# A change to a kernel

A Trainium2 kernel in raw Bass. Each change is traced through the code before it is run; then its result is given, and at the end why.

## The inputs

The reference program's inputs, by name, type and shape:

~~~text
L0_attn_x: float32 [8, 512, 128]
L0_attn_Wq: float32 [128, 128]
L0_attn_bq: float32 [128]
L0_attn_Wk: float32 [128, 128]
L0_attn_bk: float32 [128]
L0_attn_Wv: float32 [128, 128]
L0_attn_bv: float32 [128]
L0_attn_Wo: float32 [128, 128]
L0_attn_bo: float32 [128]
L0_ffn_W1: float32 [8, 128, 512]
L0_ffn_b1: float32 [8, 512]
L0_ffn_W2: float32 [8, 512, 128]
L0_ffn_b2: float32 [8, 128]
L0_ffn_Wr: float32 [128, 8]
L0_ffn_br: float32 [8]
L1_attn_Wq: float32 [128, 128]
L1_attn_Wk: float32 [128, 128]
L1_attn_Wv: float32 [128, 128]
L1_attn_Wo: float32 [128, 128]
L1_ffn_router_w: float32 [16, 128]
L1_ffn_router_b: float32 [16]
L1_ffn_w1: float32 [16, 128, 512]
L1_ffn_b1: float32 [16, 512]
L1_ffn_w2: float32 [16, 512, 128]
L1_ffn_b2: float32 [16, 128]
~~~

## The kernel

This version passes the check below. Parts that the changes do not touch are left out, as marked.

~~~python
from contextlib import ExitStack
import concourse.bass as bass
import numpy as np
from concourse import mybir
ALU = mybir.AluOpType
ACT = mybir.ActivationFunctionType
F32 = mybir.dt.float32
BF16 = mybir.dt.bfloat16
I32 = mybir.dt.int32
U32 = mybir.dt.uint32
AX_X = mybir.AxisListType.X
P = 128
D = 128
BATCHES, SEQ = 8, 512
TOKENS = BATCHES * SEQ
NT = TOKENS // P
GT = SEQ // P
NG = NT // GT
HEADS = 16
HD = D // HEADS
DFF = 512
FC = DFF // P
LN_EPS = 1e-5
# ... lines 24 to 38 left out
PARTS = 3
PRODUCTS = PARTS * PARTS
QK_ROWS = PRODUCTS * HD
STACK = 96
M_ROW = QK_ROWS
HALF = 64
GROUPS = NG * 4
QK_RING = 4
# ... lines 47 to 49 left out
EARLY = 8
LATE = 16
# ... lines 52 to 55 left out
    at, out = 0, {}
# ... lines 57 to 95 left out
    at, out = 0, {}
# ... lines 97 to 100 left out
def build(nc, x_in, cst_in, w_in, ex0_in, ex1_in, out):
# ... lines 102 to 105 left out
    with ctx:
        def sb(name, shape, dt=F32):
            return ctx.enter_context(nc.sbuf_tensor(name, shape, dt))
        def sem(name):
            return ctx.enter_context(nc.semaphore(name))
# ... lines 111 to 113 left out
        BST = sb("BST", [P, NT, 6])
        LN = sb("LN", [P, 12, NT])
# ... lines 116 to 119 left out
        XT = sb("XT", [P, 2, SEQ])
        PS = ctx.enter_context(nc.psum_tensor("PS", [P, 8 * 512], F32))
        def bank(n, a=0, b=512):
            return PS[:, 512 * n + a:512 * n + b]
# ... lines 124 to 126 left out
        def wt(name):
            a, n = WL[name]
            return WT[:, a:a + n]
# ... lines 130 to 153 left out
        PL = cv([2, GT, E1])
# ... lines 155 to 172 left out
        WE = cv([RING, WROW])
# ... lines 174 to 180 left out
        cv.at = shared
        QS = cv([QK_RING, 4, SEQ], BF16)
        KS = cv([QK_RING, 4, SEQ], BF16)
# ... lines 184 to 191 left out
        OT = cv([SEQ])
        RD = cv([GT, 4])
        AO = cv([GT, D])
        AT = cv([SEQ])
        QF = cv([2, SEQ])
        QT = cv([2, SEQ])
        QR = cv([2, SEQ])
        QP = cv([PARTS, 2, SEQ], BF16)
        cv = Carver()
        LQM = cv([2, SEQ])
        LQE = cv([2, SEQ])
        LQF = cv([2, SEQ])
# ... lines 204 to 211 left out
        LAT = cv([2, SEQ])
# ... lines 213 to 215 left out
        BUFS = [nc.dram_tensor("dispatched0", (E0 * REGION + SPARE, ROW), F32).ap(),
                nc.dram_tensor("dispatched1", (E1 * REGION, ROW), F32).ap()]
        YK = nc.dram_tensor("expert_out", (PAIRS + SLOTS, D), F32).ap()
        QKD = nc.dram_tensor("qk_products", (BATCHES, 2, PRODUCTS, P, SEQ), BF16).ap()
        s_x = [sem(f"x_loaded{c}") for c in range(XCHUNKS)]
        s_cst, s_wt = sem("cst_loaded"), sem("weights_loaded")
        s_zero, s_cleared = sem("zeros_made"), sem("scratch_cleared")
        s_dve, s_pool_chain = sem("dve_step"), sem("pool_step")
        s_var, s_sd = sem("variance_ready"), sem("deviation_ready")
        s_xs, s_tr, s_xt = sem("xs_ready"), sem("xs_transposed"), sem("xt_ready")
# ... lines 226 to 233 left out
        s_slot, s_disp = sem("slots_ready"), sem("rows_dispatched")
# ... lines 235 to 241 left out
        s_comb = sem("group_combined")
        s_out = sem("out_stored")
        s_proj, s_rope, s_rot = sem("projected"), sem("rope_read"), sem("qk_roped")
        s_hi, s_r1, s_mid, s_lo = sem("hi_part"), sem("rest1"), sem("mid_part"), sem("lo_part")
        s_qd = sem("qk_parts_stored")
# ... lines 247 to 252 stand in the diff
        s_nmi = [sem(f"max_rows_in{r}") for r in range(QK_RING)]
        s_e, s_exp = sem("scores_done"), sem("exp_done")
        s_m, s_mr = sem("max_scores_done"), sem("max_done")
        s_nmf, s_nmp, s_nmt = sem("negmax_ready"), sem("negmax_transposed"), sem("negmax_copied")
# ... lines 257 to 265 left out
        def ffn_of(L):
            return sum(k in (FFN0, FFN1) for k in SUBLAYERS[:L])
# ... lines 268 to 291 left out
        def rows0(L):
            return NG * sum(not hidden_route(j) for j in range(L))
        def batch(n):
            return 0 <= n < NG
        class Chain:
# ... lines 297 to 302 left out
            def many(self, *all_ins):
                for ins in all_ins:
                    ins.then_inc(self.s, 1)
                self.n += len(all_ins)
                self.eng.wait_ge(self.s, self.n)
        @block.sync
        def _(sp):
            xs, n = x_in.rearrange("(t p) d -> p t d", p=P), NT // XCHUNKS
            for c in range(XCHUNKS):
                if c == 1:
                    sp.dma_start(CST[:, :], cst_in).then_inc(s_cst, 16)
                    sp.dma_start(WT[:, :], w_in).then_inc(s_wt, 16)
                sp.dma_start(X[:, n * c:n * c + n, :], xs[:, n * c:n * c + n, :]).then_inc(s_x[c], 16)
            sp.wait_ge(s_zero, 1)
            for e in range(E1):
                sp.dma_start(BUFS[1][e * REGION:e * REGION + CAPACITY, :].rearrange("(p r) c -> p r c", p=P),
                             ZERO[:, 0:1, :].to_broadcast((P, S1, ROW))).then_inc(s_cleared, 16)
# ... lines 320 to 322 left out
            def fetch(L, i, u):
                f = ffn_of(L)
                src = YK[0:PAIRS, :].rearrange("(k t p) c -> p k t c", k=2, p=P)
                if not (isinstance(i, int) and i == 0):
                    sp.wait_ge(s_comb, i * 2 + (f * NG + u - 1))
                for k in range(2):
                    sp.dma_start(YC[:, u, k], src[:, k, bass.ds(i * (2 * GT) + u * GT, GT), :])\
# ... lines 330 to 334 left out
            def moe(L):
                if L and fused(L):
                    fetches(L - 1)
                f = ffn_of(L)
                m, T0 = moe_of(f), TILES0[ffn_of(L)]
                S, tiles, ex = m["S"], m["tiles"], ex_in[SUBLAYERS[L] == FFN1]
                buf = BUFS[0 if S == S0 else 1]
                if S == S0:
                    sp.wait_ge(s_tiles, first_kind(f) + 1)
                    for e in range(E0):
                        end = sp.value_load(CNT[0:1, e:e + 1], min_val=e * REGION, max_val=e * REGION + TOKENS)
                        sp.dma_start(buf[bass.ds(end, S0 * P), :].rearrange("(p r) c -> p r c", p=P),
                                     ZERO[:, :, :]).then_inc(s_tails, 16)
                    sp.wait_ge(s_tails, 16 * E0 * (first_kind(f) + 1))
                if hidden_route(L):
                    for u in range(2):
                        sp.wait_ge(s_batch[u], 16 * 2 * GT * (NG // 2))
                else:
                    sp.wait_ge(s_disp, 16 * 2 * NT * sum(k in (FFN0, FFN1) and not hidden_route(j)
                                                         for j, k in enumerate(SUBLAYERS[:L + 1])))
                if f == 0:
                    sp.wait_ge(s_cleared, CLEARED)
                def load(i, c):
                    tau, r = i * RING + c, c % RING
                    if S == S0:
                        row = sp.value_load(TS[0:1, bass.ds(tau, 1)], min_val=0, max_val=E0 * REGION + SPARE - S0 * P)
                        e = sp.value_load(ET[0:1, bass.ds(tau, 1)], min_val=0, max_val=E0 - 1)
                    else:
                        row, e = tau * REGION, tau
                    if not (isinstance(i, int) and i == 0 and c < RING):
                        sp.wait_ge(s_yc, T0 + tau - (RING - 1))
                    sp.dma_start(XP[:, r, 0:S, :], buf[bass.ds(row, S * P), :]
                                 .rearrange("(j p) c -> p j c", p=P)).then_inc(s_xp[r], 16)
                    sp.dma_start(WE[:, r, :], ex[bass.ds(e, 1)].rearrange("o p n -> p (o n)"))\
# ... lines 369 to 377 left out
                for r in range(RING):
                    sp.wait_ge(s_yo[r], scattered0(f + 1, r))
                fetch(L, 0, 0)
                fetch(L, 0, 1)
# ... lines 382 to 394 stand in the diff
                    own = slice(4 * g * SEQ, 4 * (g + 1) * SEQ)
                    upper = slice((4 * g + 2) * SEQ, 4 * (g + 1) * SEQ)
                    if G >= HI_RING:
                        sp.wait_ge(s_m, 8 * (G - HI_RING) + 8)
                    if G >= QK_RING:
                        sp.wait_ge(s_e, 16 * (G - QK_RING) + 16)
                    sp.dma_start(QS[0:QK_ROWS, r].rearrange("r h t -> r (h t)"), q[:, own]).then_inc(s_st[r], 16)
                    sp.dma_start(KS[0:QK_ROWS, r].rearrange("r h t -> r (h t)"), k[:, own]).then_inc(s_st[r], 16)
                    sp.dma_start(QH[HALF:P, z].rearrange("r h t -> r (h t)"), q[0:HALF, upper]).then_inc(s_hi_in[z], 16)
                    sp.dma_start(KH[HALF:P, z].rearrange("r h t -> r (h t)"), k[0:HALF, upper]).then_inc(s_hi_in[z], 16)
                def max_rows(G):
                    r = G % QK_RING
                    sp.wait_ge(s_nmt, G + 1)
                    for k in range(2):
                        sp.dma_start(QS[M_ROW + k:M_ROW + k + 1, r].rearrange("o h (a t) -> o (h a) t", t=P),
                                     NMT[16 * k:16 * k + 16, :]).then_inc(s_nmi[r], 16)
                sp.wait_ge(s_fill, 2)
                for G in range(-EARLY, GROUPS):
                    b, g = G // 4, G % 4
                    if 0 <= G + 3 < GROUPS:
                        if g == 1:
                            sp.wait_ge(s_qd, STORES * (b + 2))
                        load(G + 3)
                    if 0 <= G + 1 < GROUPS:
# ... lines 419 to 425 stand in the diff
                    moe(L)
                elif kind == ATTN:
                    attention(L)
            L = len(SUBLAYERS) - 1
            res = out.rearrange("(t p) d -> p t d", p=P)
            def deliver(i, u):
                t0 = i * (2 * GT) + u * GT
                sp.wait_ge(s_comb, i * 2 + (NG * ffn_of(L) + u + 1))
                sp.dma_start(res[:, bass.ds(t0, GT), :], X[:, bass.ds(t0, GT), :]).then_inc(s_out, 16)
# ... lines 435 to 440 left out
            sp.wait_ge(s_out, 16 * NG)
        @block.gpsimd
        def _(pool):
            nc.gpsimd.memset(ZERO[:, :, :], 0.0).then_inc(s_zero, 1)
            chain = Chain(pool, s_pool_chain)
            def moe(L):
                f = ffn_of(L)
                m, T0 = moe_of(f), TILES0[ffn_of(L)]
                S, tiles = m["S"], m["tiles"]
# ... lines 450 to 452 left out
                for t in range(0 if hidden_route(L) else NT):
                    if t % GT == 0:
                        pool.wait_ge(s_row, NG * f + t // GT + 1)
                        pool.wait_ge(s_slot, NG * f + t // GT + 1)
# ... lines 457 to 462 stand in the diff
                    pool.nop(nofuse=True)
                    for s in range(S):
                        pool.indirect_dma_start(YK, bass.IndirectOffsetOnAxis(ap=ID[:, r, s:s + 1], axis=0),
                                                YS[:, r, s, :], None).then_inc(s_yo[r], 16)
                whole = tiles // RING
                for i in range(0, whole):
                    for c in range(RING):
                        scatter(i, c)
# ... lines 471 to 502 stand in the diff
                a = [LN[:, k, cols] for k in range(12)]
                chain.many(pool.tensor_tensor(a[2], me, mo, ALU.add),
                           pool.tensor_tensor(a[3], me, mo, ALU.subtract),
                           pool.tensor_tensor(a[4], m2e, m2o, ALU.add))
                chain.many(pool.tensor_scalar(a[0], a[2], 0.5, None, ALU.mult),
# ... lines 508 to 510 left out
                chain(pool.tensor_scalar(a[6], a[10], 1.0 / D, LN_EPS, ALU.mult, ALU.add))
# ... lines 512 to 516 left out
            def route_rows(L, r):
                f, u, t0 = ffn_of(L), r % 2, r * GT
                cols = slice(t0, t0 + GT)
                rows = XRB[:, u]
                pool.wait_ge(s_stats, r + 1)
                chain(deviation(cols))
                if r >= 2:
                    pool.wait_ge(s_batch[u], 16 * 2 * GT * (r // 2))
                for k in range(2):
                    pool.tensor_scalar(rows[:, k, :, D], cst("tokid")[:, cols], TAG * (f + 1) + k * TOKENS, None,
                                       ALU.add).then_inc(s_pool_chain, 1)
                    chain.n += 1
                for j in range(GT):
                    ins = pool.tensor_scalar(rows[:, 0, j, 0:D], X[:, t0 + j, :], MEAN[:, t0 + j:t0 + j + 1],
                                             RSTD[:, t0 + j:t0 + j + 1], ALU.subtract, ALU.mult)
# ... lines 532 to 534 left out
            def route_send(L, r):
                f, u, t0, E = ffn_of(L), r % 2, r * GT, E0
                cols = slice(t0, t0 + GT)
# ... lines 538 to 551 left out
                chain(pool.tensor_tensor(w, w, cst("region")[:, 0:E].unsqueeze(1).to_broadcast((P, GT, E)), ALU.add))
                chain(pool.tensor_tensor(PL[:, :, :, 0:E], OH[:, :, :, 0:E],
                                         w.unsqueeze(1).to_broadcast((P, 2, GT, E)), ALU.mult))
                chain(pool.tensor_tensor(PL[:, :, :, 8:12], PL[:, :, :, 0:4], PL[:, :, :, 4:8], ALU.add))
                chain(pool.tensor_tensor(PL[:, :, :, 12:14], PL[:, :, :, 8:10], PL[:, :, :, 10:12], ALU.add))
                chain(pool.tensor_tensor(R1[:, 9:11, cols].unsqueeze(3), PL[:, :, :, 12:13], PL[:, :, :, 13:14],
                                         ALU.add))
                pool.tensor_copy(SLOT[:, :, cols], R1[:, 9:11, cols]).then_inc(s_slot, 1)
# ... lines 560 to 571 left out
        def _(act):
            def deviation(L, i=None, u=0):
                if i is None and not fused(L) and not hidden_route(L):
                    act.wait_ge(s_var, dev0(L) + 1)
                    act.activation(LN[:, 7, :], LN[:, 6, :], ACT.Sqrt).then_inc(s_sd, 1)
                elif i is not None and fused(L):
                    act.wait_ge(s_var, i * 2 + (dev0(L) + u + 1))
                    cols = bass.ds(i * (2 * GT) + u * GT, GT)
                    act.activation(LN[:, 7, cols], LN[:, 6, cols], ACT.Sqrt).then_inc(s_sd, 1)
            def transposed_group(L, i, u):
                act.wait_ge(s_tr, i * 2 + (rows0(L) + u + 1))
                act.activation(XT[:, u, :], bank(u), ACT.Copy).then_inc(s_xt, 1)
            def moe(L):
                f = ffn_of(L)
                m, T0 = moe_of(f), TILES0[ffn_of(L)]
                S, tiles = m["S"], m["tiles"]
# ... lines 588 to 591 left out
                def rows(i, u, more=True):
                    transposed_group(L, i, u)
                    act.activation(XR[:, :, bass.ds(i * 2 * GT + u * GT, GT), 0:D],
                                   XS[:, u].unsqueeze(1).to_broadcast((P, 2, GT, D)), ACT.Copy)\
# ... lines 596 to 606 left out
                def gelus(i, c):
                    tau, r = i * RING + c, c % RING
                    for q in range(FC):
# ... lines 610 to 612 left out
                        act.activation(HT[:, c % PAIR, q, 0:S * P], hidden_chunk(S, q),
                                       func, bias=WE[:, r, 2 * DFF + q:2 * DFF + q + 1]).then_inc(s_g, 1)
# ... lines 615 to 619 left out
                        gelus(i, RING + c)
                for c in range(RING * (whole + 1), tiles):
                    gelus(0, c)
            def attention(L):
# ... lines 624 to 636 stand in the diff
                    act.activation(XT[:, 1, :], bank(7), ACT.Copy).then_inc(s_xt2, 1)
                def ranks(r):
                    act.wait_ge(s_rank, NG * ffn_of(L + 1) + r + 1)
                    act.activation(RKB[:, r % 2, :], bank(7, 0, GT * E0), ACT.Copy).then_inc(s_rk, 1)
# ... lines 641 to 646 left out
                def values(G):
# ... lines 648 to 650 left out
                    act.activation(OT[:, :], bank(6), ACT.Copy).then_inc(s_ot, 1)
                def negmax(G):
# ... lines 653 to 655 left out
                    act.activation(NMT[0:32, :], bank(7, 0, P)[0:32, :], ACT.Copy).then_inc(s_nmt, 1)
                def out_rows(b):
                    act.wait_ge(s_ap, b + 1)
                    act.activation(AT[:, :], bank(7), ACT.Copy).then_inc(s_at, 1)
                def step(G, j):
                    b, g = G // 4, G % 4
                    has_e = 0 <= G < GROUPS
                    if has_e:
                        exp(G, j, 0)
                    if j == 0 and g == 2 and batch(b - 1):
                        out_rows(b - 1)
                    if j == 1 and 0 <= G + 1 < GROUPS:
# ... lines 668 to 670 left out
                    if j == 0 and g == 0 and batch(b - 3):
                        ranks(b - 3)
                    if j == 3 and g == 2 and batch(b + 2):
                        front_rows(b + 2)
                    if has_e:
                        exp(G, j, 2)
                        exp(G, j, 3)
                    if j == 3 and 0 <= G - 1 < GROUPS:
# ... lines 679 to 689 stand in the diff
                deviation(L)
                def front(i, u):
                    n = i * 2 + (u + 1)
                    act.wait_ge(s_lq, n)
# ... lines 694 to 697 left out
                    act.activation(LV[:, u, :, 0:D],
                                   PS[:, 1024:2048].rearrange("p (a b) -> p a b", a=GT)[:, :, D:2 * D],
                                   ACT.Copy).then_inc(s_lv, 1)
# ... lines 701 to 703 left out
                def back(i, u):
                    n = i * 2 + (u + 1)
                    act.wait_ge(s_la, n)
                    act.activation(LAT[:, u], bank(7), ACT.Copy).then_inc(s_lat, 1)
# ... lines 708 to 723 left out
            for L, kind in enumerate(SUBLAYERS):
                if kind in (FFN0, FFN1):
                    moe(L)
                elif kind == ATTN:
# ... lines 728 to 731 left out
        def _(pe):
            pe.wait_ge(s_cst, 16)
            pe.wait_ge(s_wt, 16)
            def transpose_group(L, i, u):
                pe.wait_ge(s_xs, i * 2 + (rows0(L) + u + 1))
# ... lines 737 to 739 left out
            def moe(L):
                f = ffn_of(L)
                m, T0 = moe_of(f), TILES0[ffn_of(L)]
# ... lines 743 to 745 left out
                def logits(i, u):
                    pe.wait_ge(s_xt, i * 2 + (rows0(L) + u + 1))
# ... lines 748 to 786 left out
                def turn(i, c):
# ... lines 788 to 816 left out
                turn(0, 0)
                turn(0, 1)
                hidden(0, 0)
                whole = (tiles - 2) // RING
                def steps(i):
                    for c in range(1, RING + 1):
                        turn(i, c + 1)
# ... lines 824 to 828 left out
                for c in range(RING * whole + 1, tiles + 1):
                    if c + 1 < tiles:
                        turn(0, c + 1)
# ... lines 832 to 834 left out
            def attention(L):
                def turn_front(b):
                    pe.wait_ge(s_xs, rows0(L) + b + 1)
                    for a in range(GT):
                        mm = pe.transpose(bank(7, P * a, P * a + P), XS[:, b % 2, a, :], ident)
                    mm.then_inc(s_tr, 1)
                def project_front(b, n):
                    if n == 0:
                        pe.wait_ge(s_xt, rows0(L) + b + 1)
                    pe.matmul(bank(7), wt(("wq", "wqr", "wk", "wkr")[n]), XT[:, 0, :], start=True, stop=True)\
                      .then_inc(s_proj, 1)
                def values_front(b):
                    for a in range(GT):
                        mm = pe.matmul(bank(7, P * a, P * a + P), XT[:, 0, P * a:P * a + P], wt("wv"),
                                       start=True, stop=True)
                    mm.then_inc(s_proj, 1)
                def scores(G, j, k):
                    if G > 0 or j > 0 or k >= 2:
                        pe.wait_ge(s_exp, 16 * G + 4 * j + k - 1)
                    pe.matmul(bank(4 + k % 2), KS[0:STACK, G % QK_RING, j, P * k:P * k + P], QS[0:STACK, G % QK_RING, j, :],
                              start=True, stop=True).then_inc(s_e, 1)
# ... lines 856 to 861 stand in the diff
                              start=True, stop=True)
                    pe.matmul(bank(2 * w + 1), QH[HALF:P, z, head, P * a:P * a + P], KH[HALF:P, z, head, :],
                              start=True, stop=True).then_inc(s_m, 1)
                def weigh(G, k):
# ... lines 866 to 892 left out
                def project(b):
                    pe.wait_ge(s_at, b + 1)
                    for a in range(GT):
                        mm = pe.matmul(bank(7, P * a, P * a + P), AT[:, P * a:P * a + P], wt("wo"),
                                       start=True, stop=True)
                    mm.then_inc(s_op, 1)
                fr = ffn_of(L + 1)
# ... lines 900 to 904 left out
                def route_logits(r):
                    pe.wait_ge(s_xt2, r + 1)
                    for a in range(GT):
                        mm = pe.matmul(bank(7, E0 * a, E0 * a + E0), XT[:, 1, P * a:P * a + P], wt("r0"),
                                       start=True, stop=True)
                    mm.then_inc(s_lg, 1)
                def route_ranks(r):
# ... lines 912 to 914 left out
                    for a in range(GT - 1):
                        pe.matmul(bank(7, E0 * (a + 1), E0 * GT).rearrange("p (a b) -> p a b", b=E0), ones_bf[:, :],
                                  m_[:, E0 * a:E0 * a + E0].unsqueeze(1).to_broadcast((P, GT - 1 - a, E0)),
                                  start=False, stop=False)
                    pe.matmul(bank(7, 0, GT * E0).rearrange("p (a b) -> p a b", b=E0), ones_bf[:, :],
                              SUM[:, r % 2, 0:E0].unsqueeze(1).to_broadcast((P, GT, E0)), start=False, stop=True)\
                      .then_inc(s_rank, 1)
                def step(G, j, read):
                    b, g = G // 4, G % 4
                    has_e, has_m, has_w = 0 <= G < GROUPS, 0 <= G + AHEAD < GROUPS, 0 <= G - 1 < GROUPS
# ... lines 925 to 933 left out
                    if j == 1 and g == 0 and batch(b + 1):
                        pe.wait_ge(*read)
                        values_front(b + 1)
                        read = (s_va, b + 2)
                    if j == 2 and g == 1 and batch(b - 2):
                        pe.wait_ge(*read)
                        turn_rows(b - 2)
                        read = (s_xt2, b - 1)
                    if j == 0 and g == 2 and batch(b - 2):
                        pe.wait_ge(*read)
                        route_logits(b - 2)
                        read = (s_lgc, NG * fr + b - 1)
                    if j == 1 and g == 2 and batch(b - 1):
                        pe.wait_ge(*read)
# ... lines 948 to 955 stand in the diff
                        pe.wait_ge(*read)
                        project_front(b + 2, j)
                        read = (s_rope, 4 * (b + 2) + j + 1)
                    if has_e:
# ... lines 960 to 967 left out
                    if j == 0 and 0 <= G + 1 < GROUPS:
                        pe.wait_ge(*read)
                        negmax(G + 1)
                        read = (s_nmt, G + 2)
                    if j == 1 and 0 <= G - 2 < GROUPS:
                        pe.wait_ge(*read)
                        turn_values(G - 2)
                        read = (s_td, G - 1)
                    if j == 3 and g == 1 and batch(b - 1):
                        pe.wait_ge(*read)
                        turn_out(b - 1)
                        read = (s_at, b)
                    if j == 3 and g == 2 and batch(b + 2):
                        project_front(b + 2, 0)
                        read = (s_rope, 4 * (b + 2) + 1)
                    if j == 3 and g == 3 and batch(b - 2):
                        pe.wait_ge(*read)
# ... lines 985 to 992 stand in the diff
                KVb = PS[:, 1024:2048].rearrange("p (a b) -> p a b", a=GT)
                def f1(i, u):
                    transpose_group(L, i, u)
                def f2(i, u):
                    n = i * 2 + (u + 1)
                    pe.wait_ge(s_xt, n + rows0(L))
                    pe.matmul(bank(4), wt("lq"), XT[:, u, :], start=True, stop=True).then_inc(s_lq, 1)
                def f3(i, u):
# ... lines 1001 to 1004 left out
                    for j in range(GT):
                        mm = pe.matmul(KVb[:, j, :], XT[:, u, P * j:P * j + P], wt("lkv"), start=True, stop=True)
# ... lines 1007 to 1029 left out
                def b4(i, u):
                    n = i * 2 + (u + 1)
                    pe.wait_ge(s_lat, n)
                    for j in range(GT):
                        mm = pe.matmul(bank(7, P * j, P * j + P), LAT[:, u, P * j:P * j + P], wt("lo"),
# ... lines 1035 to 1072 left out
        def _(dve):
# ... lines 1074 to 1079 left out
            def variance(L, cols, steps):
# ... lines 1081 to 1089 left out
                dve.tensor_scalar(a[6], a[8], 1.0 / D, LN_EPS, ALU.mult, ALU.add).then_inc(s_var, 1)
# ... lines 1091 to 1102 left out
            def combine(L, i, u, steps):
# ... lines 1104 to 1106 left out
                for k in range(2):
# ... lines 1108 to 1114 left out
                    else:
                        ins.then_inc(s_comb, 1)
            def arrive(L, i, u, steps):
                if fused(L):
                    t0 = i * (2 * GT) + GT * u
                    if L:
                        combine(L - 1, i, u, steps)
                        dve.wait_ge(s_comb, i * 2 + (NG * ffn_of(L - 1) + u + 1))
# ... lines 1123 to 1129 left out
            def normalise(L, i, u, *waits):
                for s, n in waits:
                    dve.wait_ge(s, n)
                for j in range(GT):
                    t = i * (2 * GT) + (GT * u + j)
                    ins = dve.tensor_scalar(XS[:, u, j, :], X[:, bass.ds(t, 1), :].rearrange("p a b -> p (a b)"),
                                            MEAN[:, bass.ds(t, 1)], RSTD[:, bass.ds(t, 1)],
                                            ALU.subtract, ALU.mult)
                ins.then_inc(s_xs, 1)
            def moe(L):
# ... lines 1140 to 1239 left out
                dve.tensor_tensor(r[4], r[1], r[0], ALU.subtract).then_inc(s_gap, 1)
# ... lines 1241 to 1266 left out
                def tile_out(i, c, steps):
# ... lines 1268 to 1275 left out
                    steps(dve.scalar_tensor_tensor(out=a[1], in0=idf, scalar=tag, in1=trash,
                                                   op0=ALU.subtract, op1=ALU.subtract))
# ... lines 1278 to 1280 left out
                    dve.tensor_tensor(YS[:, r_, 0:S, :], PS[:, 3072:3072 + S * P].rearrange("p (a b) -> p a b", a=S),
                                      WE[:, r_, WROW - D:WROW].unsqueeze(1).to_broadcast((P, S, D)), ALU.add)\
# ... lines 1283 to 1298 left out
                if last or not fused(L + 1):
                    for i in range(0, NG // 2):
                        for u in range(2):
                            combine(L, i, u, chain)
                            if not last:
                                dve.wait_ge(s_comb, i * 2 + (NG * f + u + 1))
                                chain(group_stats(i * (2 * GT) + GT * u))
            def attention(L):
                rc, rs = cst("rope_c"), cst("rope_s")
                def combine_front(b, k):
                    f = ffn_of(L - 1)
                    if k == 0:
                        dve.wait_ge(s_yin[b % 2], 32 * (NG // 2 * f + b // 2 + 1))
                    for j in range(GT):
                        t = b * GT + j
                        ins = dve.scalar_tensor_tensor(out=X[:, t, :], in0=YC[:, b % 2, k, j, :],
                                                       scalar=GATE[:, k, t:t + 1], in1=X[:, t, :],
                                                       op0=ALU.mult, op1=ALU.add)
                    if k == 0:
                        chain(ins)
                    else:
                        ins.then_inc(s_comb, 1)
# ... lines 1321 to 1333 stand in the diff
                    dve.wait_ge(s_proj, 5 * b + 5)
                    if b >= V_RING:
                        dve.wait_ge(s_av, 4 * (b - V_RING) + 4)
                    dve.tensor_tensor(VA[:, t0:t0 + GT, :, 0:HD],
                                      bank(7).rearrange("p (t h d) -> p t h d", t=GT, h=HEADS),
                                      wt("bv").rearrange("p (h d) -> p h d", h=HEADS).unsqueeze(1)
                                      .to_broadcast((P, GT, HEADS, HD)), ALU.add).then_inc(s_va, 1)
# ... lines 1341 to 1347 left out
                def negmax(G):
# ... lines 1349 to 1354 left out
                    dve.scalar_tensor_tensor(out=NMF[:, 1, :], in0=mx, scalar=-1.0, in1=NMB[:, :],
                                             op0=ALU.mult, op1=ALU.subtract).then_inc(s_nmf, 1)
                def normalised(G):
# ... lines 1358 to 1360 left out
                    chain(dve.reciprocal(RD[:, :, :], sums[:, :, :, HD]))
                    if gg == 0 and G >= 4:
                        dve.wait_ge(s_ap, G // 4)
                    dve.tensor_tensor(AO.rearrange("p a (h d) -> p a h d", h=HEADS)[:, :, 4 * gg:4 * gg + 4, :],
                                      sums[:, :, :, 0:HD],
                                      RD.unsqueeze(3).to_broadcast((P, GT, 4, HD)), ALU.mult)\
                       .then_inc(s_td, 1)
                def residual(b):
# ... lines 1369 to 1373 left out
                    chain(dve.tensor_tensor(xb, xb, wt("bo").unsqueeze(1).to_broadcast((P, GT, D)), ALU.add))
                    group_stats(b * GT).then_inc(s_stats, 1)
                def choose(r, part):
                    E, u, n = E0, r % 2, NG * ffn_of(L + 1) + r + 1
                    cols = slice(r * GT, r * GT + GT)
# ... lines 1379 to 1381 left out
                    R = [R1[:, k, cols] for k in range(4)]
                    eoff = cst("eoff")[:, 0:E].unsqueeze(1).to_broadcast((P, GT, E))
                    def largest(k, scores):
                        chain(dve.tensor_reduce(R[k], scores, AX_X, ALU.max))
                        chain(dve.tensor_tensor(w[0], scores, R[k].unsqueeze(2).to_broadcast((P, GT, E)), ALU.is_equal))
                    def first(k):
                        chain(dve.tensor_tensor(w[1], w[0], eoff, ALU.mult))
                        chain(dve.tensor_reduce(R[2 + k], w[1], AX_X, ALU.min))
                        chain(dve.tensor_tensor(oh[k], eoff, R[2 + k].unsqueeze(2).to_broadcast((P, GT, E)),
                                                ALU.is_equal))
                    if part == 0:
                        dve.wait_ge(s_lg, n)
                        dve.tensor_tensor(lg, bank(7, 0, GT * E).rearrange("p (a b) -> p a b", a=GT),
                                          wt("rb0").rearrange("p (a b) -> p a b", a=GT), ALU.add).then_inc(s_lgc, 1)
# ... lines 1396 to 1409 left out
                def step(G, j):
                    b, g = G // 4, G % 4
                    has_m = 0 <= G + AHEAD < GROUPS
                    if j == 1 and g == 0 and batch(b + 1):
                        values_front(b + 1)
                    if j == 1 and g == 1 and batch(b + 2):
                        combine_front(b + 2, 1)
                    if j == 3 and g == 1 and batch(b + 2):
                        norm_front(b + 2)
                    if j == 1 and g == 2 and batch(b - 1):
                        residual(b - 1)
                    if j == 2 and g == 2 and batch(b - 2):
                        choose(b - 2, 1)
                    if g == 3 and batch(b + 2):
                        rope(b + 2, j)
                    if has_m:
                        maxima(G + AHEAD, j, 0)
                    if j == 1 and 0 <= G - 2 < GROUPS:
# ... lines 1428 to 1432 left out
                    if j == 1 and g == 0 and batch(b + 2):
                        combine_front(b + 2, 0)
                    if j == 3 and g == 1 and batch(b - 2):
                        choose(b - 2, 0)
                    if j == 0 and g == 3 and batch(b - 2):
                        choose(b - 2, 2)
                    if j == 2 and g == 3 and batch(b - 2):
                        choose(b - 2, 3)
# ... lines 1441 to 1447 stand in the diff
            def linear(L):
                KVb = PS[:, 1024:2048].rearrange("p (a b) -> p a b", a=GT)
                def f1(i, u):
                    if isinstance(i, int) and i == 0:
                        normalise(L, i, u)
                    else:
                        normalise(L, i, u, (s_tr, i * 2 + (rows0(L) + u - 1)))
# ... lines 1455 to 1474 left out
                def b2(i, u, steps):
# ... lines 1476 to 1479 left out
                    steps(dve.reciprocal(LRD[:, u], LDN[:, u]))
                    dve.tensor_tensor(LAO[:, u].rearrange("p a (h d) -> p a h d", h=HEADS),
                                      num[:, :, 0:D].rearrange("p a (h d) -> p a h d", h=HEADS),
                                      LRD[:, u].unsqueeze(3).to_broadcast((P, GT, HEADS, HD)), ALU.mult)\
# ... lines 1484 to 1519 left out
            dve.tensor_copy(before_bf[:, :], cst("before"))
# ... lines 1521 to 1530 left out
STORES = 16 * 2 * PARTS
# ... lines 1532 to 1578 left out
~~~

## The check

Each version is built for the chip and then run in the instruction-level simulator with its race detector on. The run must end, and the outputs must be finite and agree with the reference within bounds. A version can fail by a data race, a semaphore race, a deadlock, NaN or inf, wrong values, a read of memory that it has not written, or a refusal by the build. The simulator fills memory that was never written with NaN and refuses most reads of bytes that still belong to an earlier tile.

## Change 1, to the kernel above

~~~diff
--- before.py
+++ after.py
@@ -247,6 +247,9 @@
         s_st1, s_rs1 = sem("front_stats_ready"), sem("front_rstd_ready")
         s_xs2, s_tr2, s_xt2 = sem("batch_rows_ready"), sem("batch_rows_transposed"), sem("batch_rows_copied")
         s_av0 = sem("av_bank_cleared")
+        s_v0, s_d0 = sem("first_variance_ready"), sem("first_deviation_ready")
+        s_rot0, s_hi0, s_r10 = sem("first_half_roped"), sem("first_hi_half"), sem("first_rest1_half")
+        s_mid0, s_lo0 = sem("first_mid_half"), sem("first_lo_half")
         s_va, s_fill = sem("v_copied"), sem("stack_filled")
         s_st = [sem(f"stack_in{r}") for r in range(QK_RING)]
         s_hi_in = [sem(f"upper_stack_in{r}") for r in range(HI_RING)]
@@ -382,13 +385,24 @@
                 if L + 1 < len(SUBLAYERS) and not fused(L + 1):
                     fetches(L)
             def attention(L):
+                def store_queries(b, n):
+                    sp.dma_start(QKD[b, 0, PARTS * n:PARTS * n + PARTS].rearrange("a r t -> r a t"),
+                                 QP[:, :, 0, :]).then_inc(s_qd, 16)
+                def store_keys(b, n):
+                    sp.dma_start(QKD[b, 1, PARTS * n:PARTS * n + PARTS].rearrange("a r t -> r a t"),
+                                 QP[:, n, 1, :].unsqueeze(1).to_broadcast((P, PARTS, SEQ))).then_inc(s_qd, 16)
                 def store(b):
-                    sp.wait_ge(s_lo, b + 1)
+                    sp.wait_ge(s_lo, b)
                     for n in range(PARTS):
-                        sp.dma_start(QKD[b, 0, PARTS * n:PARTS * n + PARTS].rearrange("a r t -> r a t"),
-                                     QP[:, :, 0, :]).then_inc(s_qd, 16)
-                        sp.dma_start(QKD[b, 1, PARTS * n:PARTS * n + PARTS].rearrange("a r t -> r a t"),
-                                     QP[:, n, 1, :].unsqueeze(1).to_broadcast((P, PARTS, SEQ))).then_inc(s_qd, 16)
+                        store_queries(b, n)
+                        store_keys(b, n)
+                def store_first():
+                    sp.wait_ge(s_lo0, 1)
+                    for n in range(PARTS):
+                        store_queries(0, n)
+                    sp.wait_ge(s_lo0, 2)
+                    for n in range(PARTS):
+                        store_keys(0, n)
                 def load(G):
                     b, g, r, z = G // 4, G % 4, G % QK_RING, G % HI_RING
                     q, k = [QKD[b, w].rearrange("a (d h) t -> (a d) (h t)", h=HEADS) for w in range(2)]
@@ -419,7 +433,9 @@
                         max_rows(G + 1)
                     if g == 0 and 2 <= b + 2 < NG:
                         fetch(L - 1, (b + 2) // 2, b % 2)
-                    if g == 0 and batch(b + 1):
+                    if G == -4:
+                        store_first()
+                    elif g == 0 and batch(b + 1):
                         store(b + 1)
             for L, kind in enumerate(SUBLAYERS):
                 if kind in (FFN0, FFN1):
@@ -457,6 +473,11 @@
                     for k in range(2):
                         pool.indirect_dma_start(buf, bass.IndirectOffsetOnAxis(ap=SLOT[:, k, t:t + 1], axis=0),
                                                 XR[:, k, t, :], None).then_inc(s_disp, 16)
+                if L == 0:
+                    pool.wait_ge(s_zero, 1)
+                    pool.wait_ge(s_disp, 16 * 2 * NT)
+                    pool.memset(QS[64:STACK], 0.0).then_inc(s_fill, 1)
+                    pool.memset(KS[64:STACK], 1.0).then_inc(s_fill, 1)
                 def scatter(i, c):
                     tau, r = i * RING + c, c % RING
                     pool.wait_ge(s_yc, T0 + tau + 1)
@@ -471,32 +492,29 @@
                 for c in range(RING * whole, tiles):
                     scatter(0, c)
             def attention(L):
-                pool.wait_ge(s_comb, NG * (ffn_of(L) - 1) + 1)
-                pool.memset(QS[64:STACK], 0.0).then_inc(s_fill, 1)
-                pool.memset(KS[64:STACK], 1.0).then_inc(s_fill, 1)
-                pool.wait_ge(s_fill, 2)
                 def deviations(b):
                     cols = slice(b * GT, b * GT + GT)
                     pool.wait_ge(s_st1, b + 1)
-                    if b == 0:
-                        chain(pool.memset(LN[:, 7, :], -0.5))
                     deviation(cols).then_inc(s_rs1, 1)
                 def rotate(b):
                     pool.wait_ge(s_rope, 4 * b + 4)
                     pool.tensor_tensor(QF[:, :, :], QF[:, :, :], QT[:, :, :], ALU.add).then_inc(s_rot, 1)
-                    pool.wait_ge(s_hi, b + 1)
+                    pool.wait_ge(s_hi, b)
                     pool.tensor_tensor(QR[:, :, :], QF[:, :, :], QP[:, 0], ALU.subtract).then_inc(s_r1, 1)
-                    pool.wait_ge(s_mid, b + 1)
+                    pool.wait_ge(s_mid, b)
                     pool.tensor_tensor(QP[:, 2], QR[:, :, :], QP[:, 1], ALU.subtract).then_inc(s_lo, 1)
+                pool.wait_ge(s_fill, 2)
+                pool.wait_ge(s_st1, 1)
+                chain(pool.memset(LN[:, 7, :], -0.5))
                 chain(pool.memset(SUM[:, 0], 0.0))
                 for b in range(-EARLY // 4, NG + 4):
                     if batch(b - 4):
                         route_send(L + 1, b - 4)
                     if batch(b - 2):
                         route_rows(L + 1, b - 2)
-                    if batch(b + 1):
+                    if batch(b + 1) and b + 1 > 0:
                         rotate(b + 1)
-                    if batch(b + 2):
+                    if batch(b + 2) and b + 2 > 0:
                         deviations(b + 2)
             def deviation(cols):
                 me, m2e, mo, m2o = [BST[:, cols, k] for k in (1, 2, 4, 5)]
@@ -624,13 +642,21 @@
                 def front_rows(b):
                     act.wait_ge(s_tr, rows0(L) + b + 1)
                     act.activation(XT[:, 0, :], bank(7), ACT.Copy).then_inc(s_xt, 1)
+                def first_parts():
+                    act.wait_ge(s_v0, 1)
+                    act.activation(LN[:, 8, 0:GT], LN[:, 6, 0:GT], ACT.Sqrt).then_inc(s_d0, 1)
+                    front_rows(0)
+                    for w in range(2):
+                        act.wait_ge(s_rot0, w + 1)
+                        act.activation(QP[:, 0, w, :], QF[:, w, :], ACT.Copy).then_inc(s_hi0, 1)
+                        act.wait_ge(s_r10, w + 1)
+                        act.activation(QP[:, 1, w, :], QR[:, w, :], ACT.Copy).then_inc(s_mid0, 1)
                 def high_part(b):
-                    act.wait_ge(s_rot, b + 1)
-                    if b > 0:
-                        act.wait_ge(s_qd, STORES * b)
+                    act.wait_ge(s_rot, b)
+                    act.wait_ge(s_qd, STORES * b)
                     act.activation(QP[:, 0], QF[:, :, :], ACT.Copy).then_inc(s_hi, 1)
                 def middle_part(b):
-                    act.wait_ge(s_r1, b + 1)
+                    act.wait_ge(s_r1, b)
                     act.activation(QP[:, 1], QR[:, :, :], ACT.Copy).then_inc(s_mid, 1)
                 def batch_rows(r):
                     act.wait_ge(s_tr2, r + 1)
@@ -679,11 +705,12 @@
                         values(G - 1)
                     if j == 2 and g == 1 and batch(b - 2):
                         batch_rows(b - 2)
-                    if j == 0 and g == 0 and batch(b + 1):
+                    if j == 0 and g == 0 and batch(b + 1) and b + 1 > 0:
                         high_part(b + 1)
-                    if j == 1 and g == 0 and batch(b + 1):
+                    if j == 1 and g == 0 and batch(b + 1) and b + 1 > 0:
                         middle_part(b + 1)
-                for G in range(-EARLY, GROUPS + LATE):
+                first_parts()
+                for G in range(4 - EARLY, GROUPS + LATE):
                     for j in range(4):
                         step(G, j)
             def linear(L):
@@ -856,6 +883,8 @@
                 def maxima(G, j, w):
                     n = 2 * j + w
                     head, a, r, z = n // GT, n % GT, G % QK_RING, G % HI_RING
+                    if 8 * G + n < 2:
+                        pe.wait_ge(s_rope, 4)
                     if 8 * G + n >= 2:
                         pe.wait_ge(s_mr, 8 * G + n - 1)
                     pe.matmul(bank(2 * w), QS[0:HALF, r, head, P * a:P * a + P], KS[0:HALF, r, head, :],
@@ -948,8 +977,7 @@
                         project(b - 1)
                         read = (s_od, b)
                     if j == 2 and g == 2 and batch(b + 2):
-                        if read:
-                            pe.wait_ge(*read)
+                        pe.wait_ge(*read)
                         turn_front(b + 2)
                         read = (s_xt, rows0(L) + b + 3)
                     if j > 0 and g == 3 and batch(b + 2):
@@ -985,8 +1013,13 @@
                         route_ranks(b - 2)
                         read = (s_rk, b - 1)
                     return read
-                read = None
-                for G in range(-EARLY, GROUPS + LATE):
+                turn_front(0)
+                pe.wait_ge(s_xt, rows0(L) + 1)
+                for n in range(4):
+                    pe.matmul(bank(n), wt(("wq", "wqr", "wk", "wkr")[n]), XT[:, 0, :], start=True, stop=True)\
+                      .then_inc(s_proj, 1)
+                read = (s_xt, rows0(L) + 1)
+                for G in range(4 - EARLY, GROUPS + LATE):
                     for j in range(4):
                         read = step(G, j, read)
             def linear(L):
@@ -1321,13 +1354,36 @@
                         dve.wait_ge(s_comb, NG * f + b + 1)
                         group_stats(b * GT).then_inc(s_st1, 1)
                 def norm_front(b):
-                    normalise(L, b // 2, b % 2, (s_rs1, b + 1))
+                    normalise(L, b // 2, b % 2, (s_rs1, b))
+                def norm_first():
+                    cols = slice(0, GT)
+                    a = [LN[:, k, cols] for k in range(12)]
+                    dve.wait_ge(s_st1, 1)
+                    chain.many(*[dve.bn_aggr(LN[:, 0:10:9, j], BST[:, j, :]) for j in range(GT)])
+                    dve.tensor_scalar(a[6], a[9], LN_EPS, None, ALU.add).then_inc(s_v0, 1)
+                    dve.wait_ge(s_d0, 1)
+                    chain(dve.reciprocal(a[9], a[8]))
+                    chain(dve.tensor_tensor(a[10], a[9], a[9], ALU.mult))
+                    chain(dve.tensor_tensor(a[11], a[10], a[6], ALU.mult))
+                    chain(dve.tensor_scalar(a[10], a[11], -0.5, 1.5, ALU.mult, ALU.add))
+                    chain(dve.tensor_tensor(a[1], a[9], a[10], ALU.mult))
+                    normalise(L, 0, 0)
+                def turn_first(w):
+                    dve.wait_ge(s_rope, 2 * w + 2)
+                    dve.tensor_tensor(QF[:, w, :], QF[:, w, :], QT[:, w, :], ALU.add).then_inc(s_rot0, 1)
+                    dve.wait_ge(s_hi0, w + 1)
+                    dve.tensor_tensor(QR[:, w, :], QF[:, w, :], QP[:, 0, w, :], ALU.subtract).then_inc(s_r10, 1)
+                def low_first(w):
+                    dve.wait_ge(s_mid0, w + 1)
+                    dve.tensor_tensor(QP[:, 2, w, :], QR[:, w, :], QP[:, 1, w, :], ALU.subtract).then_inc(s_lo0, 1)
                 def rope(b, n):
                     dve.wait_ge(s_proj, 5 * b + n + 1)
-                    if n == 0 and b > 0:
-                        dve.wait_ge(s_lo, b)
+                    if n == 0 and b == 1:
+                        dve.wait_ge(s_lo0, 2)
+                    if n == 0 and b > 1:
+                        dve.wait_ge(s_lo, b - 1)
                     to, bias, turn = ((QF, "bq", rc), (QT, "bqr", rs), (QF, "bk", rc), (QT, "bkr", rs))[n]
-                    dve.scalar_tensor_tensor(out=to[:, n // 2, :], in0=bank(7), scalar=wt(bias), in1=turn,
+                    dve.scalar_tensor_tensor(out=to[:, n // 2, :], in0=bank(7 if b else n), scalar=wt(bias), in1=turn,
                                              op0=ALU.add, op1=ALU.mult).then_inc(s_rope, 1)
                 def values_front(b):
                     t0 = b % V_RING * GT
@@ -1441,7 +1497,18 @@
                 dve.wait_ge(s_yc, TILES0[ffn_of(L)])
                 dve.memset(bank(6), 0.0).then_inc(s_av0, 1)
                 chain(dve.memset(VA[:, :, :, HD:HD + 1], 1.0))
-                for G in range(-EARLY, GROUPS + LATE):
+                combine_front(0, 0)
+                combine_front(0, 1)
+                norm_first()
+                rope(0, 0)
+                rope(0, 1)
+                turn_first(0)
+                rope(0, 2)
+                low_first(0)
+                rope(0, 3)
+                turn_first(1)
+                low_first(1)
+                for G in range(4 - EARLY, GROUPS + LATE):
                     for j in range(4):
                         step(G, j)
                 dve.wait_ge(s_od, NG)
~~~

### Trace

1. Hunks in order.
 - Seven semaphores are added: s_v0, s_d0, s_rot0, s_hi0, s_r10, s_mid0, s_lo0.
 - Sync: `store` is split, `store_first` serves batch 0, and `store(b)` waits `s_lo >= b`.
 - Pool: the QS/KS fill moves into `moe(0)`, after dispatch. `rotate` and `deviations` skip batch 0, and their counts drop by one. The LN[:,7] memset moves.
 - ACT: `first_parts` is added, batch 0 leaves `high_part` and `middle_part`, and the loop starts at G=-4.
 - PE: batch 0's transposes stay on bank 7 and its projections go to banks 0-3. `maxima` gains a wait on s_rope, and the loop starts at -4.
 - DVE: `norm_first`, `turn_first` and `low_first` are added. `rope` reads bank n for b=0. A straight prologue precedes the loop.

2. Does starting at G=-4 drop other work? In -8..-5, b=-2, so only batch(b+2)=0 holds. That covers `combine_front(0,0)`, `combine_front(0,1)`, `norm_front(0)`, `rope(0,j)`, `turn_front(0)`, `project_front(0,n)` and `front_rows(0)`. The prologues issue each of them. Sync keeps -8. Its loads run at G+3, first at G=-3, so maxima have no data before that. PE lines 925-933 are left out.

3. Shifted counts. `deviations(1)` is the first s_rs1 increment, and `norm_front(1)` waits 1. `rotate(1)` makes s_rot 1, which `high_part(1)` awaits. It makes s_hi 1, which `rotate(1)` awaits. s_r1 1, s_mid 1 and s_lo 1 follow, and `store(1)` waits s_lo 1. In the middle, `rope(4,0)` waits s_lo 3, which is batch 3's low part. At the end, `store(7)` waits 7 and s_lo ends at 7. Every count matches.

4. s_qd: `store_first` issues 3+3 DMAs of 16, which is 96 = `STORES = 16 * 2 * PARTS`. At G=-3, b=-1, `s_qd >= STORES * (b + 2)` is 96, and `store_first` was issued at G=-4. No increment is missing.

5. Batch 0 as a cycle search.
 - DVE increments s_v0, ACT takes the Sqrt and increments s_d0, and DVE computes RSTD and increments s_xs.
 - PE transposes, ACT's `front_rows(0)` copies XT, and PE projects four times (s_proj 1..4).
 - DVE runs rope 0 and 1, then adds once `s_rope >= 2` (s_rot0 1). ACT writes the high part (s_hi0 1), DVE subtracts (s_r10 1), and ACT writes the middle part (s_mid0 1).
 - DVE meanwhile runs rope 2, then `low_first(0)` (s_lo0 1). Rope 3 and the key half repeat this with 2.
 ACT's queue order (hi 0, mid 0, hi 1, mid 1) agrees with DVE's. There is no cycle.

6. Same-engine reads. The Trainium skill's VectorE page says a DVE read after write needs a semaphore. QF, written by rope 0, is read after `s_rope >= 2w+2`. The subtract reads QF after s_hi0, which follows s_rot0. `low_first` reads QR after s_mid0, which follows s_r10. The LN steps each go through `chain`, and a[6] was awaited through s_d0, since ACT read it after s_v0. bn_aggr is covered by `chain.many`. Every such read has its wait.

7. Values in `norm_first`. `LN[:, 0:10:9, j]` gives rows 0 and 9, two values per partition: mean and variance. a[6]=var+eps, a[8]=sqrt, a[9]=1/sd, a[10]=a[9]². Then a[11]=a[10]·a[6] and a[10]=1.5-0.5·a[11], so a[1]=a[9]·a[10] is a Newton step of the inverse deviation. Row 0 matches the mean that Pool's `deviation` puts in a[0]. The lines naming MEAN and RSTD are left out. ACT writes row 8 of columns 0:4 only. Pool writes row 7, or columns 4 and up for batch 1, so nothing is shared.

8. Are banks 0-3 free when PE projects? The earlier readers belong to `moe`. PE's projections follow s_xt, hence s_xs. DVE issued that after s_yc for every tile, and a tile's output needs its gelus. Afterwards DVE reads bank n. `maxima` n=0 writes banks 0 and 1, and n=1 writes banks 2 and 3; `if 8 * G + n < 2: pe.wait_ge(s_rope, 4)` stands before both. Bank × quadrant overlap is thereby ordered.

9. Bank 7: `read = (s_xt, rows0(L) + 1)` starts the loop. At G=-4, j=1, `values_front(0)` waits it and brings s_proj to 5; DVE's `values_front(0)` waits 5. At G=-2, j=2, `turn_front(1)` waits `(s_va, 1)`. The removed `if read:` is safe because read is never None. `front_rows(1)` overwrites XT[:,0] after s_tr from transposes queued behind the value matmuls. The skill's tensor page says MATMULs complete in program order.

10. Batch 1 reusing QF, QT, QR and QP. `rope(1,0)` waits `s_lo0 >= 2`, past every batch 0 reader of QF, QT and QR. `rotate(1)` waits s_rope 8, which comes after that. `high_part(1)` waits s_qd 96, so the DMAs have read QP. `rotate(1)`'s write of QP[:,2] waits s_mid 1, which ACT makes after that wait. `store_first` reads `QP[:, :, 0, :]` at s_lo0 1, which transitively follows ACT's two query parts. The keys wait for 2.

11. The moved fill. QS is carved at `cv.at = shared`, over bytes of the MoE phase, and the removed wait was `s_comb >= NG*(ffn_of(L)-1)+1`. Could the fill now hit live MoE buffers? It waits `s_disp >= 16 * 2 * NT`, so all 64 dispatch DMAs have landed and XR is dead. QS plus KS is 2·4·4·512·2 = 32,768 bytes per partition. XR holds 2·32 rows of ROW floats, and ROW is at least 129 (column D carries the token id), so at least 33,024 bytes. If XR heads the shared region, both fit inside. XR's address and the offsets of XP, WE, YS and HT stand in left-out lines, so no overlap is shown.

12. Can later work overwrite the filled rows before attention? That depends on SUBLAYERS and on the same carving, which are left out. XR is written only by a MoE without hidden route. Nothing printed shows such a step between `moe(0)` and attention.

13. Other waits lost with the block. Pool's attention now starts with `s_fill >= 2` and `s_st1 >= 1`. s_st1 is incremented after DVE waits s_comb, so the LN[:,7] and SUM memsets still follow the first combine. Sync's loads still wait `s_fill >= 2` before writing rows 64:72 of QS, and wait s_qd, which hangs on s_comb. The fill in `moe(0)` waits only on dispatch, which needs nothing behind it, so scatters are delayed but not blocked. The memsets are bf16 on SBUF from partition 64, as before.

14. Weighing. Counts, banks, reuse and prologue order all close. The riskiest new access is `pool.memset(KS[64:STACK], 1.0)` during the tile phase. `pool.wait_ge(s_disp, 16 * 2 * NT)` closes it, given the size match with XR; the hidden layout is the remaining doubt, and a failure there would appear as a data race. The forecast is a pass.

Verdict before the run: it passes the check (chance of passing: 79 in 100).

### Result

The version passed the check. It also gave the right result on a Trainium2 chip.

## Why change 1 passed

A near version failed with a data race:

~~~text
RaceCondition: Serialization hazard (Pool instruction with Q7 core 0 writing SBUF partitions 64-79 then Pool instruction with Q7 core 4 writing SBUF partitions 64-79): the earlier instruction is Pool instruction #71 and engine Pool is only synchronized with Pool instructions through #5 when the current instruction issues; two Q7 cores both reading, or both writing, the same 16 SBUF partitions at the same time can corrupt data and hang the Pool engine (seen on trn2 hardware). Make the Pool engine wait for the earlier instruction's completion before it issues the current one.
Earlier instruction:
[cut]
~~~

From that version to this one:

~~~diff
--- before.py
+++ after.py
@@ -504,4 +504,5 @@
                     pool.wait_ge(s_mid, b)
                     pool.tensor_tensor(QP[:, 2], QR[:, :, :], QP[:, 1], ALU.subtract).then_inc(s_lo, 1)
+                pool.wait_ge(s_fill, 2)
                 pool.wait_ge(s_st1, 1)
                 chain(pool.memset(LN[:, 7, :], -0.5))
~~~

The weak place is the moved fill. `pool.memset(QS[64:STACK], 0.0)` and its KS twin start at partition 64. In a Pool compute instruction the Q7 cores are counted from the operand's start partition, so core 0 writes partitions 64-79. The next printed Pool compute instruction in attention is `chain(pool.memset(LN[:, 7, :], -0.5))`, which starts at partition 0, so core 4 writes 64-79. The bytes differ, but two cores then write the same 16 partitions. The message states this hazard and says it was seen on trn2 hardware. The GPSIMD page adds that consecutive Pool instructions are not a barrier between cores.

In this version `pool.wait_ge(s_fill, 2)` stands before the LN memset, and both fills increment `s_fill` on completion. The near version differs only by lacking that line. Its message reports core 0, then core 4, on 64-79, with Pool synchronized with Pool instructions only through #5 while the earlier one is #71. Likely #71 is a fill memset and the later one the LN memset; the message as printed does not name the operands. `s_st1` comes from DVE and is no completion signal for the fills. The old kernel had `pool.wait_ge(s_fill, 2)` directly after them. On the fill's other side stands `pool.wait_ge(s_zero, 1)`, against the ZERO memset; removing it is not run.

The trace in hindsight. The forecast was right, but the deciding risk was missed: step 13 mentions `s_fill >= 2` without testing two Q7 cores on partitions 64-79, and step 14 names the fill's bytes as the riskiest access.
Step 13 is false in "waits only on dispatch": `pool.wait_ge(s_zero, 1)` stands there too.
Step 7 is false in "Pool writes row 7, or columns 4 and up for batch 1": `route_rows` at r=0 runs `chain(deviation(cols))` on columns 0:4, ordered by `pool.wait_ge(s_stats, r + 1)`.
The counts recompute: 96 for STORES, 32,768 and 33,024 bytes.
Steps 8, 11 and 12 lean on left-out bank use, carving and SUBLAYERS; the pass shows no fault there in this run.

To carry over. When Pool memsets that start at partition 64 are moved away from their completion wait, check that Pool waits for their completion (here on their semaphore; an explicit Pool drain serves too) before its next compute instruction that has another start partition and writes some of the same 16-partition groups with a different core, even if the bytes are disjoint; a wait on another engine's semaphore did not serve here.
